# A change to a kernel

A Trainium2 kernel in raw Bass. Each change is traced through the code before it is run; then its result is given, and at the end why.

## The inputs

From the reference program:

~~~python
kernel_name = 'mk_lm_tower_d1_tok_ids1024_r4_afb59c'
~~~

The reference program's inputs, by name, type and shape:

~~~text
x: int32 [8, 512]
L0_tok_embeddings: float32 [8000, 256]
L0_attn_Wk: float32 [256, 256]
L0_attn_bk: float32 [256]
L0_attn_Wq: float32 [256, 256]
L0_attn_bq: float32 [256]
L0_attn_Wv: float32 [256, 256]
L0_attn_bv: float32 [256]
L0_attn_Wbeta: float32 [16, 256]
L0_attn_bbeta: float32 [16]
L0_attn_conv_k: float32 [256, 4]
L0_attn_conv_q: float32 [256, 4]
L0_attn_conv_v: float32 [256, 4]
L0_attn_rms_w: float32 [16]
L0_attn_Wout: float32 [256, 256]
L0_attn_bout: float32 [256]
L0_ffn_router_DE: float32 [256, 8]
L0_ffn_w_in_shared_FD: float32 [512, 256]
L0_ffn_w_out_shared_DF: float32 [256, 512]
L0_ffn_w_swiglu_FD: float32 [512, 256]
L0_ffn_w_in_eDF: float32 [8, 256, 512]
L0_ffn_w_swiglu_eDF: float32 [8, 256, 512]
L0_ffn_w_out_eFD: float32 [8, 512, 256]
~~~

## The kernel

This version passes the check below. Parts that the changes do not touch are left out, as marked.

~~~python
from contextlib import ExitStack
import numpy as np
import concourse.bass as bass
from concourse import mybir
P = 128
B, L, D = 8, 512, 256
H, DH = 16, 16
C = 32
TILES = L // P
NT = B * TILES
CH = P // C
KH = D // P
# ... lines 13 to 19 left out
HQ = H // 4
TOP = 2
# ... lines 22 to 37 left out
    def wait(self, n=None):
# ... lines 39 to 42 left out
def consts():
# ... lines 44 to 52 left out
    add("ident", np.eye(P))
# ... lines 54 to 90 left out
def build(nc, ids, ids_lane, emb, wqkv, wbeta, wout, router, conv_w, qkv_b, bbeta, bout, rms, const, w_in, w_sw, w_out, out,
# ... lines 92 to 102 left out
    with ExitStack() as top:
# ... lines 104 to 127 left out
        ident = table("ident")
        with ExitStack() as ctx:
# ... lines 130 to 216 left out
            with nc.Block() as block:
                @block.sync
                def _(sp):
                    sp.dma_start(ids_sb[:, 0], ids).then_inc(s_ids, 16)
                    sp.dma_start(ids_sb[:, 1], ids_lane).then_inc(s_ids, 16)
                    for dst, src in ((cst[:], const[:, 0:KEPT]), (cst_early[:], const[:, KEPT:]), (wqkv_sb[:], wqkv), (wbeta_sb[:], wbeta), (conv_sb[:], conv_w),
                                     (qkvb_sb[:], qkv_b), (bbeta_sb[:], bbeta), (bout_sb[:], bout)):
                        sp.dma_start(dst, src).then_inc(s_w, 16)
# ... lines 225 to 235 left out
                    def by_chunk(dram, b, src, done):
                        for c in range(CH):
                            sp.dma_start(dram[:, b].rearrange("(t c) i x -> c i t x", c=CH)[c],
                                         src[c * C:(c + 1) * C]).then_inc(done, 16)
# ... lines 240 to 291 left out
                def _(pe):
                    pe.wait_ge(s_w, 16 * 8 + 1)
                    for b in range(0, B):
                        for k in range(KH):
                            if k == 0:
                                pe.wait_ge(s_vt, b * 2 + 1)
                            for t in range(TILES):
                                pe.wait_ge(s_xhat, b * TILES + t + 2)
                                ins = pe.transpose(p_t[k][:, t * P:(t + 1) * P], xhat[:, t, k * P:(k + 1) * P], ident)
# ... lines 301 to 333 left out
                        for u in range(4):
# ... lines 335 to 342 left out
                            for s in range(4):
                                t, k = 2 * (u % 2) + s // 2, s % 2
                                src = kT[:, k, t * P:(t + 1) * P] if u < 2 else cv[:, 2, k, t * P:(t + 1) * P]
                                ins = pe.transpose(p_t[u % 2][:, s * P:(s + 1) * P], src, ident)
# ... lines 347 to 360 left out
                def _(act):
# ... lines 362 to 364 left out
                    def batch(b):
                        for k in range(KH):
                            act.wait_ge(s_xtr, b * KH + k + 2)
                            act.copy(xT[:, k, :], p_t[k][:]).then_inc(s_xT, 1)
# ... lines 369 to 389 left out
                        for u in range(2):
                            act.wait_ge(s_ttr, b * 4 + u + 2)
                            act.copy(kk[:, 2 * u:2 * u + 2, :, 0, :].rearrange("p t h d -> p (t h) d"),
# ... lines 393 to 411 left out
                def _(dve):
# ... lines 413 to 457 left out
                    def batch(b, first=False):
# ... lines 459 to 505 left out
                        for u in range(4):
                            t = slice(2 * (u % 2), 2 * (u % 2) + 2)
                            dve.wait_ge(s_kt if u < 2 else s_vt, b * 2 + u % 2 + 2)
                            src = kk[:, t, :, 0, :] if u < 2 else v_tok[:, t, :].rearrange("p t (h d) -> p t h d", d=DH)
                            dve.tensor_tensor(bv[:, t, :, u // 2, :].rearrange("p t h d -> p (t h) d"),
                                              src.rearrange("p t h d -> p (t h) d"),
# ... lines 512 to 534 left out
        with ExitStack() as ctx:
# ... lines 536 to 554 left out
            o_n = pair_of("o_n", [P, D])
# ... lines 556 to 560 left out
            xn = pair_of("xn", [P, D])
            xnT = pair_of("xnT", [P, KH, P])
# ... lines 563 to 567 left out
            p_yz = ps(ctx, "p_yz", [P, HQ, P])
            p_u = ps(ctx, "p_u", [P, D])
            p_o = ps(ctx, "p_o", [P, D])
            p_x = ps(ctx, "p_turn", [P, KH, P])
            p_xf = p_x[:].rearrange("p k l -> p (k l)")
# ... lines 573 to 578 left out
            S = {n: sem(ctx, "b_" + n) for n in (
                "q_scaled", "yz_summed", "yz_ready", "y_ready", "u_summed", "u_ready", "w_summed", "state_ready", "o_summed",
                "o_squared", "o_sum_ready", "o_rms_ready", "var_ready", "std_ready", "o_ready", "o_turned", "oT_ready", "out_projected", "h_ready", "xn_ready", "xn_turned", "xnT_ready",
                "scored", "score_copied", "chain")}
            made.clear()
            def chunk(s):
                return s % NC_BATCH
            def states(s):
                return s // NC_BATCH * (NC_BATCH - 1) + min(chunk(s) + 1, NC_BATCH - 1)
            def k_loads(s):
                return sum(1 for e in range(s % 2, s + 1, 2) if chunk(e) < NC_BATCH - 1)
            def lane(n):
                return slice(n * C, (n + 1) * C)
            with nc.Block() as block:
                @block.sync
                def _(sp):
                    for dst, src in ((wout_in[:], wout), (router_sb[:], router), (rms_sb[:], rms)):
                        sp.dma_start(dst, src).then_inc(s_weights, 16)
                    def load_q(n):
                        if n >= 2:
                            sp.wait_ge(S["o_summed"], TILES * (n - 1))
                        first, t = n // TILES * GROUP, n % TILES
                        for f in range(4):
                            for half in range(2):
                                for b in range(GROUP):
                                    sp.dma_start(qq[n % 2][C * f + DH * half:C * f + DH * half + DH, b],
                                                 qT_dram[first + b, :, t * P:(t + 1) * P].rearrange(
                                                     "(n f d) l -> f d n l", f=4, d=DH)[f]).then_inc(s_qq[n % 2], 16)
                    def load_yz(s):
                        if s >= 2:
                            sp.wait_ge(S["yz_summed"], s - 1)
                        b, c, i = s // NC_BATCH * GROUP, chunk(s), s % 2
                        sp.dma_start(bv[i][:].rearrange("p h d -> p (h d)"),
                                     bv_dram[c, b:b + GROUP].rearrange("b i x -> (b i) x")).then_inc(s_bv[i], 16)
                        for n in range(GROUP):
                            sp.dma_start(xbd[i][lane(n), :, lane(n)],
                                         x_dram[c, b + n].rearrange("k (h i) -> k h i", i=C)).then_inc(s_xbd[i], 16)
                    def load_kk(s):
                        if chunk(s) == NC_BATCH - 1:
                            return
                        if s >= 2:
                            sp.wait_ge(S["w_summed"], states(s - 2))
                        b, c, i = s // NC_BATCH * GROUP, chunk(s), s % 2
                        sp.dma_start(kk[i][:].rearrange("p h d -> p (h d)"),
                                     kk_dram[c, b:b + GROUP].rearrange("b i x -> (b i) x")).then_inc(s_kk[i], 16)
                    def load_scores(s):
                        if s >= 2:
                            sp.wait_ge(S["o_summed"], s - 1)
                        b, c, i = s // NC_BATCH * GROUP, chunk(s), s % 2
                        sp.dma_start(sT[i][:].rearrange("p h d -> p (h d)"),
                                     sT_dram[c, b:b + GROUP].rearrange("b i x -> (b i) x")).then_inc(s_sTin[i], 16)
                    sp.wait_ge(s_zeroed, 2)
                    for s in range(NT):
                        load_yz(s)
                        load_kk(s)
                        load_scores(s)
                        if s == 0:
                            load_q(0)
                        if s % TILES == 1 and s + TILES - 1 < NT:
                            load_q(s // TILES + 1)
                @block.gpsimd
                def _(pool):
                    for i in range(2):
                        pool.memset(xbd[i][:], 0.0).then_inc(s_zeroed, 1)
                    def scale_q(n, b):
                        t = n % TILES
                        pool.wait_ge(s_qq[n % 2], 16 * 8 * GROUP * (n // 2 + 1))
                        pool.tensor_tensor(qq[n % 2][:, b], qq[n % 2][:, b],
                                           table("q_scale")[:, t * P:(t + 1) * P].unsqueeze(1).to_broadcast([P, HQ, P]),
                                           ALU.mult).then_inc(S["q_scaled"], 1)
                    for b in range(GROUP):
                        scale_q(0, b)
                    for n in range(1, NT // TILES):
                        for b in range(GROUP):
                            scale_q(n, b)
                @block.tensor
                def _(pe):
                    def yz(s):
                        pe.wait_ge(s_bv[s % 2], 16 * (s // 2 + 1))
                        pe.wait_ge(s_xbd[s % 2], 16 * GROUP * (s // 2 + 1))
# ... lines 659 to 664 stand in the diff
                                                start=True, stop=True)
                        ins.then_inc(S["yz_summed"], 1)
                    def take_z(s):
                        pe.wait_ge(S["yz_ready"], s + 1)
                        if s:
                            pe.wait_ge(S["u_ready"], s)
                        for n in range(HQ):
                            for b in range(GROUP):
                                ins = pe.matmul(p_u[lane(b), n * 4 * DH:(n + 1) * 4 * DH], yz_ch[s % 2][:, n, lane(b)], table("pick_z"),
                                                start=(n == 0), stop=False, skip_group_check=True)
                        if chunk(s) == 0:
                            ins.then_inc(S["u_summed"], 1)
                    def read_y(s):
                        if chunk(s) == 0:
                            return
                        pe.wait_ge(S["y_ready"], s + 1)
                        pe.wait_ge(S["state_ready"], 2 * states(s - 1))
                        for n in range(HQ):
                            for b in range(GROUP):
                                ins = pe.matmul(p_u[lane(b), n * 4 * DH:(n + 1) * 4 * DH], y_ch[s % 2][:, n, lane(b)],
                                                state[s % 2][:, b, n, :], start=False, stop=True, skip_group_check=True)
                        ins.then_inc(S["u_summed"], 1)
                    def read_q(s):
                        if s:
                            pe.wait_ge(S["o_ready"], s)
                        if chunk(s) == 0:
                            return
                        n4 = s // TILES
                        pe.wait_ge(S["q_scaled"], GROUP * (n4 + 1))
                        tok = slice(s % TILES * C, s % TILES * C + C)
                        for n in range(HQ):
                            for b in range(GROUP):
                                pe.matmul(p_o[lane(b), n * 4 * DH:(n + 1) * 4 * DH], qq[n4 % 2][:, b, n, tok],
                                          state[s % 2][:, b, n, :], start=(n == 0), stop=False, skip_group_check=True)
                    def grow(s):
                        if chunk(s) == NC_BATCH - 1:
                            return
                        pe.wait_ge(S["u_ready"], s + 1)
                        pe.wait_ge(s_kk[s % 2], 16 * k_loads(s))
                        if s:
                            pe.wait_ge(S["state_ready"], 2 * states(s - 1))
                        for n in range(HQ):
                            for b in range(GROUP):
                                ins = pe.matmul(p_w[:, b, n * 4 * DH:(n + 1) * 4 * DH],
                                                kk[s % 2][lane(b), 4 * n:4 * n + 4, :].rearrange("p h d -> p (h d)"),
                                                u[s % 2][lane(b), n * 4 * DH:(n + 1) * 4 * DH],
                                                start=(chunk(s) == 0 and n == 0), stop=False, skip_group_check=True)
                        ins.then_inc(S["w_summed"], 1)
                    def inside(s):
                        pe.wait_ge(S["u_ready"], s + 1)
                        pe.wait_ge(s_sTin[s % 2], 16 * (s // 2 + 1))
                        for hd in range(H):
                            for b in range(GROUP):
                                ins = pe.matmul(p_o[lane(b), hd * DH:(hd + 1) * DH], sT[s % 2][lane(b), hd, :],
# ... lines 719 to 733 stand in the diff
                        for k in range(KH):
                            ins = pe.matmul(p_xf, oT[s % 2][:, k, :], wout_sb[:, k, :], start=(k == 0), stop=(k == KH - 1))
# ... lines 736 to 754 stand in the diff
                        if 1 <= s <= NT:
                            turn_o(s - 1)
                        if s < NT:
                            grow(s)
                            if s + 1 < NT:
                                yz(s + 1)
                            inside(s)
                        if 1 <= s <= NT:
# ... lines 763 to 771 stand in the diff
                        act.wait_ge(S["yz_summed"], s + 1)
                        if s >= 2:
                            act.wait_ge(S["u_summed"], s - 1)
                        act.copy(yz_ch[s % 2][:], p_yz[:]).then_inc(S["yz_ready"], 1)
                        act.activation(y_ch[s % 2][:], p_yz[:], ACT.Copy, scale=table("minus_y")).then_inc(S["y_ready"], 1)
                    def u_out(s):
                        act.wait_ge(S["u_summed"], s + 1)
                        if s >= 2:
                            act.wait_ge(S["o_summed"], s - 1)
                        act.copy(u[s % 2][:], p_u[:]).then_inc(S["u_ready"], 1)
                    def oT_out(s):
                        act.wait_ge(S["o_turned"], s + 1)
                        if s >= 2:
                            act.wait_ge(S["out_projected"], s - 1)
                        act.copy(oT[s % 2][:], p_x[:]).then_inc(S["oT_ready"], 1)
                    def square(s):
                        act.wait_ge(S["o_summed"], s + 1)
                        if s >= 2:
                            act.wait_ge(S["o_ready"], s - 1)
                        act.activation(osq[s % 2][:], p_o[:], ACT.Square).then_inc(S["o_squared"], 1)
                    def head_sqrt(s):
                        i = s % 2
                        act.wait_ge(S["o_sum_ready"], s + 1)
                        if s >= 2:
                            act.wait_ge(S["o_ready"], s - 1)
                        act.activation(o_rms[i][:], o_sum[i][:], ACT.Sqrt, bias=table("rms_eps"), scale=1.0 / DH
                                       ).then_inc(S["o_rms_ready"], 1)
                    def row_sqrt(s):
                        i = s % 2
                        act.wait_ge(S["var_ready"], s + 1)
                        if s >= 2:
                            act.wait_ge(S["xn_ready"], s - 1)
                        act.activation(std[i][:], mv[i][:, 1:2], ACT.Sqrt, bias=table("ln_eps")).then_inc(S["std_ready"], 1)
                    def store_xn(s):
                        act.wait_ge(S["xn_ready"], s + 1)
                        act.dma_start(xn_dram[s], xn[s % 2][:]).then_inc(s_xn_out[s % 2], 16)
                    def xnT_out(s):
                        act.wait_ge(S["xn_turned"], s + 1)
# ... lines 810 to 816 stand in the diff
                                      ).then_inc(s_xnT_out[s % 2], 16)
                    yz_out(0)
                    for s in range(NT + 2):
                        if s < NT:
                            u_out(s)
                        if 1 <= s <= NT:
                            oT_out(s - 1)
                        if s + 1 < NT:
                            yz_out(s + 1)
                        if s < NT:
                            square(s)
                            head_sqrt(s)
                        if 1 <= s <= NT:
                            row_sqrt(s - 1)
                        if s >= 2:
                            store_xn(s - 2)
                            xnT_out(s - 2)
                        if s >= 3:
                            store_xnT(s - 3)
                    store_xnT(NT - 1)
                    for i in range(2):
                        act.wait_ge(s_xn_out[i], 16 * (NT // 2))
                        act.wait_ge(s_xnT_out[i], 16 * (NT // 2))
                @block.vector
                def _(dve):
                    link = Chain(dve, S["chain"], -1)
                    dve.wait_ge(s_weights, 16 * 3)
                    for k in range(KH):
                        dve.tensor_scalar(wout_sb[:, k, :], wout_in[:, k, :], rms_sb[:, 0:1], None, ALU.mult).then_inc(s_wout, 1)
                    def state_out(s):
                        if chunk(s) == NC_BATCH - 1:
                            return
                        dve.wait_ge(S["w_summed"], states(s))
                        for n in range(0, GROUP, 2):
                            dve.tensor_tensor(state[(s + 1) % 2][:, n:n + 2].rearrange("p b n x -> p b (n x)").rearrange(
                                                  "p b (n x) -> p b n x", n=HQ),
                                              p_w[:, n:n + 2, 0:D].rearrange("p b (n x) -> p b n x", n=HQ),
                                              table("own_head").unsqueeze(1).unsqueeze(1).to_broadcast([P, 2, HQ, 4 * DH]),
                                              ALU.mult).then_inc(S["state_ready"], 1)
                    def head_sum(s):
                        i = s % 2
                        dve.wait_ge(S["o_squared"], s + 1)
                        if s >= 2:
                            dve.wait_ge(S["o_rms_ready"], s - 1)
                        dve.tensor_reduce(o_sum[i][:], osq[i][:].rearrange("p (h d) -> p h d", d=DH), AX, ALU.add
                                          ).then_inc(S["o_sum_ready"], 1)
                    def head_norm(s):
                        i = s % 2
                        dve.wait_ge(S["o_rms_ready"], s + 1)
                        link.did(dve.reciprocal(o_scale[i][:], o_rms[i][:]))
                        link.wait()
                        if s >= 2:
                            dve.wait_ge(S["o_turned"], s - 1)
                        dve.tensor_tensor(o_n[i][:].rearrange("p (h d) -> p h d", d=DH), p_o[:].rearrange("p (h d) -> p h d", d=DH),
                                          o_scale[i][:].unsqueeze(2).to_broadcast([P, H, DH]), ALU.mult).then_inc(S["o_ready"], 1)
                    def residual(s):
                        i = s % 2
                        dve.wait_ge(S["out_projected"], s + 1)
                        dve.tensor_tensor(h[:, s, :], p_xf, h[:, s, :], ALU.add).then_inc(S["h_ready"], 1)
                        dve.wait_ge(S["h_ready"], s + 1)
                        link.did(dve.bn_stats(stats[i][:], h[:, s, :]))
                        link.wait()
                        if s >= 2:
                            dve.wait_ge(S["xn_ready"], s - 1)
                        dve.bn_aggr(mv[i][:], stats[i][:]).then_inc(S["var_ready"], 1)
                    def norm(s):
                        i = s % 2
                        dve.wait_ge(S["std_ready"], s + 1)
                        link.did(dve.reciprocal(rstd[i][:], std[i][:]))
                        link.wait()
                        if s >= 2:
                            dve.wait_ge(s_xn_out[i], 16 * (s // 2))
                            dve.wait_ge(S["xn_turned"], s - 1)
                        dve.tensor_scalar(xn[i][:], h[:, s, :], mv[i][:, 0:1], rstd[i][:, 0:1], ALU.subtract, ALU.mult
                                          ).then_inc(S["xn_ready"], 1)
                    def gate(s):
                        i = s % 2
                        dve.wait_ge(S["scored"], s + 1)
                        dve.tensor_copy(score[i][:], p_xf[:, 0:E]).then_inc(S["score_copied"], 1)
                        dve.wait_ge(S["score_copied"], s + 1)
                        link.did(dve.max(best[i][:], score[i][:]))
                        link.wait()
                        link.did(dve.max_index(best_at[i], best[i][:], score[i][:]))
                        link.wait()
                        link.did(dve.tensor_copy(best_f[i][:], best_at[i][:, 0:TOP]))
                        link.wait()
# ... lines 903 to 909 stand in the diff
                        if 1 <= s <= NT:
                            residual(s - 1)
                        if s < NT:
# ... lines 913 to 920 stand in the diff
            UNITS = B * FK
            X_IN, ROWS = 5, 4
            wi = sb(ctx, "wi", [P, E + 1, KH, F])
            ws = sb(ctx, "ws", [P, E + 1, KH, F])
            wo = sb(ctx, "wo", [P, E + 1, FK, D])
            xnT = [sb(ctx, f"xnT_c{i}", [P, KH, L]) for i in range(2)]
            x_rows = [sb(ctx, f"x_rows{i}", [P, 2, D]) for i in range(3)]
            rows = [sb(ctx, f"rows{i}", [P, TOP, WIDE]) for i in range(ROWS)]
            silu = [sb(ctx, f"silu{i}", [P, F]) for i in range(2)]
            hid_all = sb(ctx, "hid_all", [P, FK, L])
            hid, hidT = [hid_all[:, i, :] for i in range(2)], [hid_all[:, 2 + i, :] for i in range(2)]
            x_in = [sb(ctx, f"x_in{i}", [P, WIDE]) for i in range(X_IN)]
            xT = [sb(ctx, f"xT_c{i}", [P, KH, P]) for i in range(2)]
            y_sb = [sb(ctx, f"y_sb{i}", [P, D]) for i in range(2)]
            gate = sb(ctx, "gate", [P, NT, TOP])
            slot_of = sb(ctx, "slot_of", [P, NT, TOP], U32)
            expert_of = sb(ctx, "expert_of", [P, SLOTS], I32)
            count = sb(ctx, "count", [P, NT, E])
            total = sb(ctx, "total", [P, NT, E])
            upto = sb(ctx, "upto", [P, E, NT])
            place = sb(ctx, "place", [P, NT, E])
            chosen = sb(ctx, "chosen", [P, NT, TOP, E])
            slot_f = sb(ctx, "slot_f", [P, NT, TOP])
            padded_i = sb(ctx, "padded_i", [P, E], I32)
            padded = sb(ctx, "padded", [P, E])
            end = sb(ctx, "end", [P, E])
            base = sb(ctx, "base", [P, E])
            past = sb(ctx, "past", [P, SLOTS, E])
            past_n = sb(ctx, "past_n", [P, SLOTS])
            p_m = [ps(ctx, f"p_m{i}", [P, F]) for i in range(2)]
            p_s = [ps(ctx, f"p_s{i}", [P, F]) for i in range(2)]
            p_y = [ps(ctx, f"p_y{i}", [P, 2, D]) for i in range(2)]
            p_h = ps(ctx, "p_h", [P, FK, P])
            p_x = ps(ctx, "p_x", [P, KH, P])
            s_shared = sem(ctx, "c_weights_shared")
            s_w = sem(ctx, "c_weights")
            s_xnT = [sem(ctx, f"c_xnT_loaded{i}") for i in range(2)]
            s_rows_in = [sem(ctx, f"c_rows_loaded{i}") for i in range(3)]
            s_scat = [sem(ctx, f"c_scattered{i}") for i in range(ROWS)]
            s_x = [sem(ctx, f"c_x_loaded{i}") for i in range(X_IN)]
            s_acc, s_out = sem(ctx, "c_y_added"), sem(ctx, "c_out_started")
            S = {n: sem(ctx, "c_" + n) for n in (
                "counted", "summed", "chain", "routed", "gates_ready", "ids_set", "rows_ready", "mid_summed", "sw_summed",
                "silu_ready", "hid_ready", "y_summed", "y_out", "x_turned", "xT_ready", "hid_turned", "hidT_ready")}
            made.clear()
            out_rows = out[0:NT].rearrange("t p d -> (t p) d").rearrange("(b c i) d -> b c i d", b=B, i=C)
            def unit_tiles(n):
                return range(min(NT, 3 * n // 2), min(NT, 3 * (n + 1) // 2))
            with nc.Block() as block:
                @block.sync
                def _(sp):
                    def load_rows(j):
                        if j >= 3:
                            sp.wait_ge(S["rows_ready"], 4 * (j - 2))
                        sp.dma_start(x_rows[j % 3][:], xn_dram[2 * j:2 * j + 2].rearrange("t p d -> p t d")
                                     ).then_inc(s_rows_in[j % 3], 16)
                    def load_xnT(b):
                        if b >= 2:
                            sp.wait_ge(S["sw_summed"], FK * (b - 1))
                        sp.dma_start(xnT[b % 2][:], xnT_dram[b]).then_inc(s_xnT[b % 2], 16)
                    def load_expert(e):
                        for dst, src in ((wi, w_in), (ws, w_sw), (wo, w_out)):
                            sp.dma_start(dst[:, e], src[e]).then_inc(s_w, 16)
                    load_xnT(0)
                    for dst, src in ((wi, w_in), (ws, w_sw), (wo, w_out)):
                        sp.dma_start(dst[:, SHARED], src[SHARED]).then_inc(s_shared, 16)
                    for j in range(3):
                        load_rows(j)
                    load_xnT(1)
                    for j in range(3, NT // 2):
                        if j - 3 < E:
                            load_expert(j - 3)
                        load_rows(j)
                        if j in (5, 8, 11, 14):
                            load_xnT(j // 3 + 1)
                    for b in range(6, B):
                        load_xnT(b)
                    for i in range(ROWS):
                        sp.wait_ge(s_scat[i], 16 * TOP * NT // ROWS)
                    for s in range(SLOTS):
# ... lines 1001 to 1006 left out
                def _(pe):
# ... lines 1008 to 1013 left out
                    def shared_up(b, f):
# ... lines 1015 to 1020 left out
                        for k in range(KH):
                            ins = pe.matmul(p_m[n % 2][:], wi[:, SHARED, k, cols], xnT[b % 2][:, k, :],
# ... lines 1023 to 1026 left out
                        for k in range(KH):
                            ins = pe.matmul(p_s[n % 2][:], ws[:, SHARED, k, cols], xnT[b % 2][:, k, :],
# ... lines 1029 to 1041 left out
                    def turn_x(s):
# ... lines 1043 to 1045 left out
                        for k in range(KH):
                            ins = pe.transpose(p_x[:, k, :], x_in[s % X_IN][:, k * P:(k + 1) * P], ident)
# ... lines 1048 to 1061 left out
                    def turn_hid(s):
# ... lines 1063 to 1065 left out
                        for f in range(FK):
                            ins = pe.transpose(p_h[:, f, :], hid[s % 2][:, f * P:(f + 1) * P], ident)
# ... lines 1068 to 1101 left out
                def _(act):
                    act.activation(gate[:], best_score[:], ACT.Sigmoid).then_inc(S["gates_ready"], 1)
# ... lines 1104 to 1109 left out
                    def scale_rows(t):
# ... lines 1111 to 1114 left out
                        for k in range(TOP):
                            act.activation(rows[q][:, k, 0:D], x_rows[j % 3][:, t % 2, :], ACT.Copy,
                                           scale=gate[:, t, k:k + 1]).then_inc(S["rows_ready"], 1)
                    def xT_out(s):
                        act.wait_ge(S["x_turned"], s + 1)
                        act.copy(xT[s % 2][:], p_x[:]).then_inc(S["xT_ready"], 1)
                    def hidT_out(s):
                        act.wait_ge(S["hid_turned"], s + 1)
                        act.copy(hidT[s % 2], p_h[:].rearrange("p f t -> p (f t)")).then_inc(S["hidT_ready"], 1)
# ... lines 1124 to 1273 left out
~~~

## The check

Each version is built for the chip and then run in the instruction-level simulator with its race detector on. The run must end, and the outputs must be finite and agree with the reference within bounds. A version can fail by a data race, a semaphore race, a deadlock, NaN or inf, wrong values, a read of memory that it has not written, or a refusal by the build. The simulator fills memory that was never written with NaN and refuses most reads of bytes that still belong to an earlier tile.

## Change 1, to the kernel above

~~~diff
--- before.py
+++ after.py
@@ -659,6 +659,8 @@
                         if s:
                             pe.wait_ge(S["yz_ready"], s)
                             pe.wait_ge(S["y_ready"], s)
+                        if s >= 4:
+                            pe.wait_ge(S["xnT_ready"], s - 3)
                         for n in range(HQ):
                             for f in range(4):
                                 ins = pe.matmul(p_yz[C * f:C * f + C, n, :], bv[s % 2][:, 4 * n + f, :], xbd[s % 2][:, 4 * n + f, :],
@@ -719,15 +721,13 @@
                                                 u[s % 2][lane(b), hd * DH:(hd + 1) * DH],
                                                 start=(chunk(s) == 0 and hd == 0), stop=True, skip_group_check=True)
                         ins.then_inc(S["o_summed"], 1)
-                    def turn(src, done):
-                        for k in range(KH):
-                            ins = pe.transpose(p_x[:, k, :], src[:, k * P:(k + 1) * P], ident)
-                        ins.then_inc(S[done], 1)
                     def turn_o(s):
                         pe.wait_ge(S["o_ready"], s + 1)
                         if s >= 2:
                             pe.wait_ge(S["score_copied"], s - 1)
-                        turn(o_n[s % 2], "o_turned")
+                        for k in range(KH):
+                            ins = pe.transpose(p_x[:, k, :], o_n[s % 2][:, k * P:(k + 1) * P], ident)
+                        ins.then_inc(S["o_turned"], 1)
                     def project(s):
                         pe.wait_ge(S["oT_ready"], s + 1)
                         pe.wait_ge(s_wout, KH)
@@ -736,19 +736,25 @@
                         ins.then_inc(S["out_projected"], 1)
                     def turn_xn(s):
                         pe.wait_ge(S["xn_ready"], s + 1)
-                        pe.wait_ge(S["h_ready"], min(s + 2, NT))
+                        pe.wait_ge(S["yz_ready"], min(s + 4, NT))
+                        pe.wait_ge(S["y_ready"], min(s + 4, NT))
                         if s:
-                            pe.wait_ge(S["score_copied"], s)
-                        turn(xn[s % 2], "xn_turned")
+                            pe.wait_ge(S["xnT_ready"], s)
+                        for k in range(KH):
+                            ins = pe.transpose(p_yz[:, k, :], xn[s % 2][:, k * P:(k + 1) * P], ident)
+                        ins.then_inc(S["xn_turned"], 1)
                     def route(s):
                         pe.wait_ge(S["xnT_ready"], s + 1)
+                        pe.wait_ge(S["h_ready"], min(s + 2, NT))
                         for k in range(KH):
                             ins = pe.matmul(p_xf[:, 0:E], xnT[s % 2][:, k, :], router_sb[:, k, :], start=(k == 0), stop=(k == KH - 1))
                         ins.then_inc(S["scored"], 1)
                     pe.wait_ge(s_weights, 16 * 3)
                     yz(0)
                     take_z(0)
-                    for s in range(NT + 2):
+                    for s in range(NT + 3):
+                        if s >= 3:
+                            route(s - 3)
                         if s < NT:
                             read_y(s)
                             read_q(s)
@@ -763,9 +769,8 @@
                             project(s - 1)
                         if s + 1 < NT:
                             take_z(s + 1)
-                        if s >= 2:
+                        if 2 <= s < NT + 2:
                             turn_xn(s - 2)
-                            route(s - 2)
                 @block.scalar
                 def _(act):
                     def yz_out(s):
@@ -810,7 +815,7 @@
                         if s >= 2:
                             act.wait_ge(s_xnT_out[s % 2], 16 * (s // 2))
                             act.wait_ge(S["scored"], s - 1)
-                        act.copy(xnT[s % 2][:], p_x[:]).then_inc(S["xnT_ready"], 1)
+                        act.copy(xnT[s % 2][:], p_yz[:, 0:KH, :]).then_inc(S["xnT_ready"], 1)
                     def store_xnT(s):
                         act.wait_ge(S["xnT_ready"], s + 1)
                         act.dma_start(xnT_dram[s // TILES, :, :, s % TILES * P:(s % TILES + 1) * P], xnT[s % 2][:]
@@ -903,7 +908,9 @@
                         for k in range(TOP):
                             link.did(dve.tensor_scalar(picks[:, s, k, :], table("experts"), best_f[i][:, k:k + 1], None, ALU.is_equal))
                         link.did(dve.tensor_copy(best_score[:, s, :], best[i][:, 0:TOP]))
-                    for s in range(NT + 2):
+                    for s in range(NT + 3):
+                        if s >= 3:
+                            gate(s - 3)
                         if s < NT:
                             state_out(s)
                             head_sum(s)
@@ -913,8 +920,6 @@
                             head_norm(s)
                         if 1 <= s <= NT:
                             norm(s - 1)
-                        if s >= 2:
-                            gate(s - 2)
         early.close()
         with ExitStack() as ctx:
             SHARED = E
~~~

### Trace

1. The diff, hunk by hunk.
 - `yz(s)`: adds a wait on `xnT_ready >= s - 3` for s >= 4, before writing `p_yz`.
 - `turn` is removed. `turn_o` is inlined, still into `p_x`, with `o_ready` and `score_copied` waits unchanged.
 - `turn_xn`: the target moves from `p_x` to `p_yz[:, k, :]`. The `h_ready` and `score_copied >= s` waits go; waits on `yz_ready`, `y_ready` (`min(s + 4, NT)`) and `xnT_ready >= s` come.
 - `route`: gains `h_ready >= min(s + 2, NT)` and still writes `p_xf[:, 0:E]`.
 - PE loop: `range(NT + 3)`, `route(s - 3)` first in the trip, `turn_xn(s - 2)` last for 2 <= s < NT + 2.
 - `xnT_out` (ACT) reads `p_yz[:, 0:KH, :]`.
 - DVE loop: `range(NT + 3)`, `gate(s - 3)` first in the trip, old `gate(s - 2)` removed.

2. Shapes. NT = 8 * 4 = 32, HQ = 4, KH = 2. `p_yz` is [128, 4, 128]: 512 elements per partition, one 2 KiB bank if fp32, the width that `ps` seems to default to. The transposes fill slices 0 and 1, 128 columns each, from partition 0, as in `p_x`. The copy `p_yz[:, 0:KH, :]` is [128, 2, 128], matching `xnT[i]`. ACT reads PSUM and writes SBUF, which is legal. The operands close.

3. Do the transposes overwrite yz data still needed? In PE trip s, `yz(s + 1)` comes before `turn_xn(s - 2)`. That call waits for `yz_ready` and `y_ready` >= min(s + 2, 32). `yz_out(s + 1)` increments each to s + 2 after reading `p_yz`.
 - s = 2: yz(3) has been issued, and the wait is 4, met by `yz_out(3)`.
 - s = 16: the wait is 18, from `yz_out(17)`.
 - s = 32 and 33: the wait is 32, from `yz_out(31)`.
 Closed by `pe.wait_ge(S["y_ready"], min(s + 4, NT))`.

4. Does the next yz overwrite the transpose before ACT has read it? `turn_xn(s - 2)` in trip s is read by `xnT_out(s - 2)`, which raises `xnT_ready` to s - 1. Next comes `yz(s + 2)` in trip s + 1, waiting for `xnT_ready >= s - 1`.
 - yz(4) in trip 3 waits for 1, given by `xnT_out(0)`.
 - yz(31) in trip 30 waits for 28, given by `xnT_out(27)`, whose transpose was in trip 29.
 - yz(3) in trip 2 precedes the first transpose, so it needs no wait.
 After the last yz, `turn_xn(30)` waits for `xnT_ready` 30 and `turn_xn(31)` for 31. Every `p_yz` handover is covered, bank conflict included.

5. Do `has_written` bits suffer in `p_yz`? The Trainium skill's PSUM page says a first-matmul flag clears bits over the bank and written quadrants. Every yz matmul has `start=True, stop=True`, so no partial sum is open there. The bits are harmless.

6. Is there a cycle of waits? Trip s, middle value 16:
 - PE `route(13)` needs `xnT_ready` 14 (ACT trip 15) and `h_ready` 15 (`residual(14)`, DVE trip 15).
 - DVE `gate(13)` needs `scored` 14, from that route at the head of PE trip 16.
 - PE trip 15 ends with `turn_xn(13)`: `xn_ready` 14 from `norm(13)` in DVE trip 14, and `yz_ready` 17 from ACT trip 15.
 - ACT trip 15 needs `o_sum_ready` 16 and `var_ready` 15, both from DVE trip 15. `xnT_out(13)` needs `scored` 12, from `route(11)` in PE trip 14.
 - DVE trip 15 needs `out_projected` 15, from `project(14)` in PE trip 15, ahead of `turn_xn(13)`.
 All edges point to earlier positions.
 Tail: ACT `xnT_out(31)` in trip 33 needs `scored` 30, from `route(29)` in PE trip 32. PE trip 34 holds only `route(31)`, and DVE trip 34 only `gate(31)`. No deadlock.

7. `p_x`, the other bank: `route(s - 3)`, then `turn_o(s - 1)`, then `project(s - 1)` in PE trip s. Before route, the last use is `residual(s - 2)` reading `p_xf`. Route waits for `h_ready >= min(s - 1, 32)`, which `residual(s - 2)` gives. In trip 3 that is 2, from `residual(1)`. Closed.

8. Does `turn_o` overwrite scores or the projection? `turn_o(s - 1)` waits for `score_copied >= s - 2` from s = 3 on, and `gate(s - 3)` gives s - 2. In trip 3: `turn_o(2)` waits for 1, from `gate(0)`. In trip 2, `turn_o(1)` waits for `o_ready` 2; `head_norm(1)` follows `residual(0)`, which itself waits for `h_ready` 1. `project` waits for `oT_ready`, so `oT_out` has read first. Closed.

9. Does `route(r)` overwrite the scores of `gate(r - 1)` before they are copied? The old order had `turn_xn(r)` wait for `score_copied >= r`; that wait is removed and `route` has none. For r up to 30 a substitute stands between the two routes: `turn_o(r + 1)` in PE trip r + 2 waits for `score_copied >= r`.
 - r = 1: `turn_o(2)` in trip 3 waits for 1.
 - r = 30: `turn_o(31)` in trip 32 waits for 30, covering `gate(29)`.
 - r = 31: the substitute would be `turn_o(32)` in trip 33, but `if 1 <= s <= NT` stops at trip 32. No `turn_o` stands between `route(30)` in trip 33 and `route(31)` in trip 34.

10. Can another chain order `gate(30)`'s copy before `route(31)`? PE after `route(30)`:
 - `turn_xn(31)`: `xn_ready` 32, `yz_ready` 32, `y_ready` 32, `xnT_ready` 31.
 - `route(31)`: `xnT_ready` 32 and `h_ready` 32.
 `xn_ready` 32 comes from `norm(31)` and `h_ready` 32 from `residual(31)`, both in DVE trip 32, before `gate(30)` in DVE trip 33. `xnT_ready` 32 comes from `xnT_out(31)`, which waits for `xn_turned` 32, a past store and `scored >= 30`. `scored` 30 is a PE increment from `route(29)` and carries nothing from `gate(30)`. The other late ACT waits, `xn_ready` and store semaphores, also predate `gate(30)`. None of these waits depends on the `score_copied` increment to 31.

11. The pair is therefore `dve.tensor_copy(score[i][:], p_xf[:, 0:E])` in `gate(30)` and the `route(31)` matmuls into `p_xf[:, 0:E]`. They touch the same PSUM bytes and bank on different engines with no order between them. In time the copy probably runs earlier, since a transpose and an ACT copy lie between the routes, so values may come out right. The ordering is still missing on every schedule.

12. Remaining places. `xnT[i]` is reused after `scored >= s - 1` and the store wait, both kept. `xn[i]` is guarded by `xn_turned` and `s_xn_out`. `gate`'s own `score_copied >= s + 1` has one incrementer on one queue. `picks` and `best_score` still receive all 32 indices. These places hold.

13. Weighing: the `p_yz` reuse is sound, no cycle exists, and operands are legal. One fault remains, the tail of the loop, where removing `score_copied` from `turn_xn` leaves `route(31)` unordered with `gate(30)`. The race detector should be expected to report this PSUM conflict before any value comparison fails.

Verdict before the run: it fails with a data race (chance of passing: 7 in 100).

### Result

The version failed with a data race.

~~~text
PsumBankConflict: PSUM bank conflict (core 0): PE WRITE(p_turn) and the earlier DVE READ(p_turn) both use PSUM bank 7, partitions 0-31, and nothing orders them: the earlier instruction is DVE instruction #1502 and engine PE is only synchronized with DVE instructions through #1501.
Prior Instruction I-13199 : DVE TensorCopy wait:S[b_scored]>=31 out=[dt.float32@score0_set:[[8, 128], [1, 8]]] in=[dt.float32@p_turn_set:[[256, 128], [1, 8]]]  update:S[b_score_copied]++1
Current Instruction I-11225 :  PE Matmult wait:S[b_h_ready]>=32 out=[dt.float32@p_turn_set:[[256, 128], [1, 8]]] in=[dt.float32@router_sb_set:[[16, 128], [1, 8]], dt.float32@xnT1_set:[[256, 128], [1, 128]]] start_tensor_calc=True stop_tensor_calc=False tile_size=(128, 128) tile_position=(0, 0) 
~~~

## Trying a fix

Steps 9 to 11 found this fault. DVE #1502 is the `tensor_copy` of `gate(30)`, waiting for `scored` 31; the PE matmul waiting for `h_ready` 32 is the first of `route(31)`, and PE has seen DVE only through #1501. `route` must itself wait for `score_copied >= s`.

~~~diff
--- before.py
+++ after.py
@@ -747,4 +747,6 @@
                         pe.wait_ge(S["xnT_ready"], s + 1)
                         pe.wait_ge(S["h_ready"], min(s + 2, NT))
+                        if s:
+                            pe.wait_ge(S["score_copied"], s)
                         for k in range(KH):
                             ins = pe.matmul(p_xf[:, 0:E], xnT[s % 2][:, k, :], router_sb[:, k, :], start=(k == 0), stop=(k == KH - 1))
~~~

`route(31)` now waits for `score_copied` 31, which the copy in `gate(30)` raises after reading `p_turn`. That copy needs only `scored` 31 from `route(30)`, one PE trip earlier, and earlier DVE work, so the added wait closes no cycle. For smaller indices it is equally satisfiable. The remaining risk is a second fault hidden behind the first, in the `p_yz` handovers or at the block's end; the trace's counts there hold, so a pass is likely. Chance of passing: 90 in 100.

The patched version passed the check.

The pass confirms that the wait in `route` orders `gate(30)`'s copy before `route(31)`, and no second fault showed in the simulator; the patched version was not run on a chip. The patch cures the fault and keeps the move to `p_yz`. For r from 1 to 30 the wait adds no order: `turn_o(r + 1)`, one PE trip before `route(r)`, has already waited for the same count. The data race needed it only at r = 31. A wait at that index alone would also do.

## Why change 1 failed

The deciding rule is the detector's: two engines in one PSUM bank and the same partitions need an order between them. Before the change, `score_copied >= 31` in `turn_xn(31)`, just ahead of `route(31)`, gave it. The Trainium skill's PSUM page makes the hazard real on a chip: overlapping accesses raise `PSUM_COLLISION` and mostly spoil the read. Whether the timing there makes them meet was not run.

The trace in hindsight. The forecast was right. Steps 9 and 10 decided it: the substitute wait in `turn_o` ends at `turn_o(31)`, and no other wait reaches `gate(30)`.

Step 7 is false at the last trip. It says "Before route, the last use is `residual(s - 2)`". At s = 34 there is no `residual(32)`; the last use is the score read of `gate(30)`, which `h_ready` 32 does not cover. Step 9 supplies the correction without saying so.

Step 2 rests the bank size on the left-out `ps`. The pass of the patched version supports steps 3, 4 and 6 in the simulator.

To carry over. When a wait moves away or is dropped as implied by a neighbouring stage, run the loop's drain trips by hand: a stage guarded by `if 1 <= s <= NT` stops supplying its order before the later stages finish.
